# A change to a kernel

A Trainium2 kernel in raw Bass. Each change is traced through the code before it is run; then its result is given, and at the end why.

## The inputs

From the reference program:

~~~python
kernel_name = 'mk_early_fusion_embed_d1_tok_img1024_r4_0df3c2'
~~~

The reference program's inputs, by name, type and shape:

~~~text
x: float32 [4, 3, 96, 96]
x_txt: int32 [4, 512]
L0_tok_cls_token: float32 [1, 1, 256]
L0_tok_cls_pos_embedding: float32 [1, 1, 256]
L0_tok_ln1_g: float32 [768]
L0_tok_ln1_b: float32 [768]
L0_tok_W: float32 [768, 256]
L0_tok_bias: float32 [256]
L0_tok_ln2_g: float32 [256]
L0_tok_ln2_b: float32 [256]
L0_txt_t0: float32 [5000, 256]
L0_txt_t1: float32 [10000, 64]
L0_txt_t2: float32 [10000, 16]
L0_txt_w0: float32 [256, 256]
L0_txt_w1: float32 [64, 256]
L0_txt_w2: float32 [16, 256]
L0_attn_A_log: float32 [256, 16]
L0_attn_D_param: float32 [256]
L0_attn_W_B: float32 [16, 256]
L0_attn_W_C: float32 [16, 256]
L0_attn_W_delta: float32 [256, 256]
L0_attn_b_delta: float32 [256]
L0_ffn_router_w: float32 [8, 256]
L0_ffn_expert_bias: float32 [8]
L0_ffn_w1: float32 [8, 512, 256]
L0_ffn_w3: float32 [8, 512, 256]
L0_ffn_w2: float32 [8, 256, 512]
L0_ffn_sw1: float32 [2, 512, 256]
L0_ffn_sw3: float32 [2, 512, 256]
L0_ffn_sw2: float32 [2, 256, 512]
~~~

## The kernel

This version passes the check below. Parts that the changes do not touch are left out, as marked.

~~~python
import math
from contextlib import ExitStack
import numpy as np
import concourse.bass as bass
from concourse import mybir
FP32 = mybir.dt.float32
BF16 = mybir.dt.bfloat16
I32 = mybir.dt.int32
U32 = mybir.dt.uint32
ALU = mybir.AluOpType
ACT = mybir.ActivationFunctionType
AX = mybir.AxisListType
P = 128
B = 4
IMG, CH, PATCH = 96, 3, 16
HP = IMG // PATCH
NPATCH = HP * HP
PDIM = CH * PATCH * PATCH
PC = PDIM // P
D = 256
DH = D // P
TXT = 512
KT = TXT // P
NIMG = NPATCH + 1
L = NIMG + TXT
TILES = KT + 1
NT = B * TILES
N = 16
R = P // N
GROUPS = D // R
LC = (L + 1) // 2
LP = 2 * LC
HID = 512
E = 8
NSH = 2
TOPK = 2
KD = D // P
KH = HID // P
CUTS = (0, 5000, 15000, 25000)
DIMS = (256, 64, 16)
ECOLS = sum(DIMS)
NOWHERE = 100000.0
# ... lines 43 to 48 stand in the diff
SLOTS = 8
def tile_rows(k):
# ... lines 51 to 85 stand in the diff
def embed_scan_moe(nc, a):
    before, beside, after = schedule()
    order = {}
    for x in before + [y for p in beside for y in p] + after:
        if x[0] in USES_BANK:
# ... lines 91 to 97 stand in the diff
    def turn_of(x):
        return order[x] // 2 + 1
    ctx = ExitStack()
    with ctx:
        def sem(name):
            return ctx.enter_context(nc.semaphore(name))
        def sb(name, shape, dt=FP32, where=ctx):
            return where.enter_context(nc.sbuf_tensor(name, shape, dt))
        h_all = sb("h_all", [P, NT, D])
        x2_all = sb("x2_all", [P, NT, D])
        ident = sb("ident", [P, P])
        ones = sb("ones", [P, P])
# ... lines 110 to 112 left out
        logit = sb("logit", [P, NT, E])
# ... lines 114 to 137 left out
        rstd = sb("rstd", [P, TILES])
# ... lines 139 to 143 left out
        gated = sb("gated", [P, NSH * KH, L], where=shared_mem)
        x2T = sb("x2T", [P, KD, L], where=shared_mem)
        tanh_h = sb("tanh_h", [P, 2, WC], where=shared_mem)
        silu_h = sb("silu_h", [P, 2, WC], where=shared_mem)
        flat = gated[:, :, :].rearrange("p a b -> p (a b)")
        pair = 2 * NPATCH
        patches = flat[0:pair, 0:2 * PDIM].rearrange("p (m c) -> p m c", m=2)
        w_tok = flat[:, 2 * PDIM:2 * PDIM + PC * D].rearrange("p (c d) -> p c d", c=PC)
        pT = flat[:, 2 * PDIM + PC * D:2 * PDIM + PC * D + 2 * PC * pair].rearrange("p (m c t) -> p m c t", m=2, c=PC)
        scan_mem = ExitStack()
        parts = sb("parts", [P, 2, 3, DH, LP], BF16, scan_mem)
        stack = sb("stack", [96, 2, 2 * 4, LP], BF16, scan_mem)
        xT = sb("xT", [P, 2, DH, LP], where=scan_mem)
        zed = sb("zed", [P, DH, LP], where=scan_mem)
        aux = sb("aux", [P, DH, LP], where=scan_mem)
        Bn = sb("Bn", [P, 2, LP], where=scan_mem)
        Cn = sb("Cn", [P, 2, LP], where=scan_mem)
# ... lines 161 to 164 left out
        xn = rows[:, 0:TILES * D].rearrange("p (k c) -> p k c", k=TILES)
        eT = sb("eT", [P, 2, 3, P], where=scan_mem)
# ... lines 167 to 170 left out
        b_delta = sb("b_delta", [P, DH], where=scan_mem)
# ... lines 172 to 181 left out
        g1 = sb("g1", [P, PC], where=scan_mem)
# ... lines 183 to 188 left out
        himg = sb("himg", [pair, 2, D], where=scan_mem)
        istat = sb("istat", [pair, 2, 6], where=scan_mem)
        imv = sb("imv", [pair, 2], where=scan_mem)
# ... lines 192 to 208 left out
        sorted_x = nc.dram_tensor("sorted_x", (RT * P, D), FP32).ap()
# ... lines 210 to 220 left out
        rows_in = [sem(f"rows_in{b}") for b in range(B)]
        stack_in = [sem(f"stack_in{h}") for h in range(DH)]
        zero_out = sem("zero_out")
        bank_full = [sem("bank_full0"), sem("bank_full1")]
        bank_free = [sem("bank_free0"), sem("bank_free1")]
# ... lines 226 to 240 stand in the diff
        part1 = sem("part1")
        rest1 = sem("rest1")
        part2 = sem("part2")
        part3 = sem("part3")
        sel_ready = sem("sel_ready")
        a_ready = sem("a_ready")
        spread_delta = sem("spread_delta")
        spread_dx = sem("spread_dx")
# ... lines 249 to 263 stand in the diff
        act_done = sem("act_done")
        both_ready = sem("both_ready")
        rank_ready = sem("rank_ready")
        gap_ready = sem("gap_ready")
# ... lines 268 to 274 stand in the diff
        up_done = sem("up_done")
        rsilu_ready = sem("rsilu_ready")
# ... lines 277 to 281 left out
        y_out = [sem("y_out0"), sem("y_out1")]
        back_in = [sem(f"back_in{i}") for i in range(4)]
# ... lines 284 to 289 stand in the diff
            for G, items in enumerate(beside):
                visit_scan(G)
                for x in items:
                    visit(x)
            for x in after:
                visit(x)
        def group(G):
            b, g = divmod(G, GROUPS)
# ... lines 298 to 305 stand in the diff
            sp.dma_start(patches, a["patches"].rearrange("(m p) c -> p m c", m=2)).then_inc(image_in, 16)
            sp.dma_start(ident[:, :], a["ident"]).then_inc(image_in, 16)
            sp.dma_start(g1[:, :], a["ln1_g"]).then_inc(image_in, 16)
            sp.dma_start(b1[:, :], a["ln1_b"]).then_inc(image_in, 16)
            sp.dma_start(w_tok, a["W"].rearrange("(c p) d -> p c d", p=P)).then_inc(image_in, 16)
            for dst, src in ((w_emb[:, :, :], a["w_emb"]),
                             (tok_bias[:, :], a["tok_bias"]),
                             (g2, a["ln2_g"].to_broadcast([pair, D])),
                             (b2, a["ln2_b"].to_broadcast([pair, D])),
# ... lines 315 to 317 left out
                             (b_delta[:, :], a["b_delta"]), (d_par[:, :], a["d_par"]),
# ... lines 319 to 322 left out
                sp.dma_start(dst, src).then_inc(const_in, 16)
            for dst, src in ((w1s, a["sw1"]), (w3s, a["sw3"]), (w2s, a["sw2"]),
# ... lines 325 to 349 stand in the diff
                    sp.wait_ge(xgt_full, j - 1)
                sp.dma_start(xg[:, j % 2, :], sorted_x[j * P:(j + 1) * P, :]).then_inc(xg_in[j % 2], 16)
            for t in range(NT):
                b, k = divmod(t, TILES)
                n, c0 = tile_rows(k)
                sp.wait_ge(result_ready, t + 1)
                sp.dma_start(a["out"][b, c0:c0 + n, :], h_all[0:n, t, :]).then_inc(out_done[t % 4], 16)
            for i in range(4):
                sp.wait_ge(out_done[i], 16 * (NT // 4))
        @block.gpsimd
        def _(pool):
            nc.gpsimd.memset(minus_half[:, :], -0.5)
            nc.gpsimd.memset(rows[:, :], 0.0).then_inc(rows_zero, 1)
            pool.wait_ge(rows_zero, 1)
            def scan_part(G):
# ... lines 365 to 381 stand in the diff
                        pool.wait_ge(local_ready, 1)
                    for k in range(KT):
                        c0 = 0
                        for t in range(3):
                            pool.indirect_dma_start(
                                erow[:, k, c0:c0 + DIMS[t]], None, a[f"t{t}"],
# ... lines 388 to 403 stand in the diff
            for t in range(NT):
                n, _ = tile_rows(t % TILES)
                for k in range(TOPK):
                    pool.indirect_dma_start(
                        sorted_x, bass.IndirectOffsetOnAxis(ap=slot[k][0:n, t:t + 1], axis=0),
                        x2_all[0:n, t, :], None).then_inc(scattered, 16)
            pool.wait_ge(y_out[0], 16 * ((RT + 1) // 2))
            pool.wait_ge(y_out[1], 16 * (RT // 2))
            for t in range(NT):
                n, _ = tile_rows(t % TILES)
# ... lines 414 to 420 left out
        def _(pe):
            def enter(x):
                n = order[x]
                if n >= 2:
                    pe.wait_ge(bank_free[n % 2], n // 2)
                return fill[n % 2]
            def leave(x, ins):
                ins.then_inc(bank_full[bank_of(x)], 1)
            def scan_part(G):
# ... lines 430 to 436 stand in the diff
                        pe.wait_ge(decay_ready, G)
                    for c in range(2):
                        last = nc.tensor.matmul(p_delta[:, c, :], sel[:, i, :], stack[:, 0, 4 * h + j, c * LC:(c + 1) * LC],
# ... lines 440 to 443 left out
                    for c in range(2):
                        last = nc.tensor.matmul(p_dx[:, c, :], sel[:, i, :], stack[:, 1, 4 * h + j, c * LC:(c + 1) * LC],
                                                start=True, stop=True)
                    last.then_inc(spread_dx, 1)
                if 6 <= G < NG + 4 and G % 4 == 2:
                    q = G // 4 - 1
                    b, h, i, _ = group(4 * q)
# ... lines 451 to 459 left out
            def item(x):
# ... lines 461 to 469 left out
                elif kind == "immul":
# ... lines 471 to 476 left out
                    leave(x, nc.tensor.matmul(f[0:pair, 0:D], ones[0:1, 0:pair], tok_bias[:, :], start=False, stop=True))
                elif kind == "etrans":
                    b, k = x[1:]
                    f = enter(x)
                    if k == 0:
                        pe.wait_ge(rows_in[b], 16 * 3 * KT)
                    nc.tensor.transpose(f[:, 0:P], erow[:, k, 0:P], ident[:, :])
                    nc.tensor.transpose(f[:, P:2 * P], erow[:, k, P:2 * P], ident[:, :])
                    leave(x, nc.tensor.transpose(f[0:ECOLS - D, 2 * P:3 * P], erow[:, k, D:ECOLS], ident[:, :]))
# ... lines 486 to 492 stand in the diff
                                              start=False, stop=True))
                elif kind == "place":
# ... lines 495 to 497 left out
                    nc.tensor.matmul(f[0:NIMG, 0:D], shift[:, b % 2, :], himg[:, b // 2, :], start=True, stop=False)
                    leave(x, nc.tensor.matmul(f[0:NIMG, 0:D], cls_put[:, :], cls[:, :], start=False, stop=True))
                elif kind == "xtrans":
                    b, k = x[1:]
                    n, _ = tile_rows(k)
                    f = enter(x)
                    pe.wait_ge(xn_ready, b + 1)
                    for h in range(DH):
                        last = nc.tensor.transpose(f[:, h * P:h * P + n], xn[0:n, k, h * P:(h + 1) * P], ident[0:n, 0:n])
                    leave(x, last)
# ... lines 508 to 514 stand in the diff
                    leave(x, last)
                elif kind == "bcproj":
                    b, w, c = x[1:]
                    f = enter(x)
                    for k in range(KD):
                        last = nc.tensor.matmul(f[:, 0:LC], w_bc[:, k, w, :],
                                                xT[:, b % 2, k, c * LC:(c + 1) * LC], start=(k == 0), stop=(k == KD - 1))
                    leave(x, last)
                elif kind == "ytrans":
                    b, k = x[1:]
                    n, c0 = tile_rows(k)
                    f = enter(x)
                    pe.wait_ge(y_ready, DH * (b + 1))
# ... lines 528 to 530 left out
                elif kind == "x2trans":
                    b, k = x[1:]
                    n, _ = tile_rows(k)
                    f = enter(x)
                    pe.wait_ge(x2_ready, b + 1)
                    for h in range(DH):
                        last = nc.tensor.transpose(f[:, h * P:h * P + n], x2_all[0:n, b * TILES + k, h * P:(h + 1) * P],
                                                   ident[0:n, 0:n])
                    leave(x, last)
# ... lines 540 to 546 stand in the diff
                            nc.tensor.matmul(f[0:n, k * E:(k + 1) * E], x2T[:, h, c0:c0 + n], router[:, h, :],
                                             start=(h == 0), stop=False)
                        last = nc.tensor.matmul(f[0:n, k * E:(k + 1) * E], ones[0:1, 0:n], ebias[:, :], start=False, stop=True)
                    leave(x, last)
                elif kind == "hidden":
                    b, j, c = x[1:]
                    e, m = divmod(j, KH)
# ... lines 554 to 556 left out
                    for w, o in ((w1s, 0), (w3s, WC)):
                        for k in range(KD):
                            last = nc.tensor.matmul(f[:, o:o + WC], w[:, k, e, m * P:(m + 1) * P],
                                                    x2T[:, k, c * WC:(c + 1) * WC], start=(k == 0), stop=(k == KD - 1))
                    leave(x, last)
                elif kind == "down":
# ... lines 563 to 569 stand in the diff
                                                start=(j == 0), stop=(j == NSH * KH - 1))
                    leave(x, last)
                elif kind == "route":
                    pe.wait_ge(both_ready, 1)
                    m = both[:, :, :].rearrange("p t e -> p (t e)")
                    nc.tensor.matmul(psum[:, 0, 0:NT * E], before_me[:, :], m, start=True, stop=True)
                    nc.tensor.matmul(psum[:, 1, 0:NT * E], ones[:, :], m, start=True, stop=True).then_inc(rank_ready, 1)
            pe.wait_ge(image_in, 16 * IMAGE_LOADS)
            places(scan_part, item)
            def xtrans(j):
                pe.wait_ge(xg_in[j % 2], 16 * (j // 2 + 1))
                if j:
                    pe.wait_ge(xgT_ready, j)
                for h in range(KD):
                    last = nc.tensor.transpose(psum[:, 0, h * P:(h + 1) * P], xg[:, j % 2, h * P:(h + 1) * P], ident[:, :])
                last.then_inc(xgt_full, 1)
# ... lines 586 to 603 left out
            def down(j):
                pe.wait_ge(rgT_ready, j + 1)
                if j:
                    pe.wait_ge(ry_ready, j)
                ex = pe.value_load(tile_expert[0:1, j:j + 1], min_val=0, max_val=E - 1)
                for m in range(KH):
                    last = nc.tensor.matmul(psum[:, 7, 0:D], rgT[:, j % 2, m, :], w2r[:, m, bass.ds(ex, 1), :],
                                            start=(m == 0), stop=(m == KH - 1))
                last.then_inc(down_done, 1)
# ... lines 613 to 624 left out
        def _(act):
            steps = [0]
            def link(ins):
                steps[0] += 1
                ins.then_inc(act_done, 1)
                act.wait_ge(act_done, steps[0])
            def full(x):
                act.wait_ge(bank_full[bank_of(x)], turn_of(x))
# ... lines 633 to 637 left out
            def scan_part(G):
                if G < NG:
# ... lines 640 to 643 left out
                    nc.scalar.activation(decay[:, G % 2, :].rearrange("p (c t) -> p c t", c=2), p_delta, ACT.Exp,
                                         scale=a_neg[:, G % GROUPS:G % GROUPS + 1]).then_inc(decay_ready, 1)
            def item(x):
                kind = x[0]
                if kind == "etrans":
# ... lines 649 to 671 stand in the diff
                    f = full(x)
# ... lines 673 to 737 stand in the diff
                    nc.scalar.activation(gate[1][:, :], gate[1][:, :], ACT.Exp).then_inc(gap_exp, 1)
            places(scan_part, item)
            for j in range(RT + 1):
                if j < RT:
# ... lines 742 to 744 left out
                    nc.scalar.copy(xgT[:, j % 2, :, :].rearrange("p c t -> p (c t)"), psum[:, 0, 0:D]).then_inc(xgT_ready, 1)
                if j >= 1:
                    if j >= 2:
# ... lines 748 to 751 left out
                        nc.scalar.copy(ry[:, y % 2, :], psum[:, 7, 0:D]).then_inc(ry_ready, 1)
# ... lines 753 to 762 left out
            nc.scalar.copy(ry[:, y % 2, :], psum[:, 7, 0:D]).then_inc(ry_ready, 1)
# ... lines 764 to 766 left out
        def _(dve):
            steps = [0]
            def link(ins):
                steps[0] += 1
                ins.then_inc(dve_done, 1)
                dve.wait_ge(dve_done, steps[0])
            def full(x):
# ... lines 774 to 785 stand in the diff
                lo, hi = CUTS[t], CUTS[t + 1]
                link(v.tensor_scalar(inside[:, t, :], ids_f[:, :], float(lo), None, ALU.is_ge))
                link(v.scalar_tensor_tensor(inside[:, t, :], ids_f[:, :], float(hi), inside[:, t, :], ALU.is_lt, ALU.mult))
                link(v.scalar_tensor_tensor(local_f[:, t, :], ids_f[:, :], float(lo) + NOWHERE, inside[:, t, :],
# ... lines 790 to 800 stand in the diff
                    v.tensor_tensor(ring[:, G % SLOTS, :].rearrange("p (c t) -> p c t", c=2), p_dx,
                                    Bn[:, b % 2, :].rearrange("p (c t) -> p c t", c=2), ALU.mult).then_inc(bx_ready, 1)
                if 1 <= G <= NG:
# ... lines 804 to 807 left out
                    v.tensor_tensor_scan(r, decay[:, s % 2, :], r, 0.0, ALU.mult, ALU.add).then_inc(state_ready, 1)
                if 2 <= G <= NG + 1:
# ... lines 810 to 812 left out
                    v.tensor_tensor(r, r, Cn[:, (s // GROUPS) % 2, :], ALU.mult).then_inc(hc_ready, 1)
                if G >= 19 and (G - 19) % 16 == 0:
                    n = (G - 19) // 16
# ... lines 816 to 829 stand in the diff
                for k in range(TILES):
# ... lines 831 to 836 stand in the diff
                                           ALU.subtract, ALU.mult)
                return last
            def item(x):
                kind = x[0]
                if kind == "image":
# ... lines 842 to 847 left out
                    link(v.bn_aggr(imv[:, :], istat[:, :, :].rearrange("p a b -> p (a b)")))
                    v.tensor_scalar(var_eps[0:pair, 0:1], imv[:, 1:2], EPS, None, ALU.add).then_inc(var_ready, 1)
                    dve.wait_ge(rstd_ready, norms[x])
                    v.tensor_scalar(patches[:, m, :], patches[:, m, :], imv[:, 0:1], rstd[0:pair, 0:1],
                                    ALU.subtract, ALU.mult).then_inc(patch_ready, 1)
                elif kind == "imtrans":
# ... lines 854 to 861 stand in the diff
                    m = x[1]
                    f = full(x)
                    link(v.bn_stats(istat[:, 0, :], f[0:pair, 0:D]))
# ... lines 865 to 930 stand in the diff
                    link(v.tensor_reduce(top[k][:, :], src[:, :, :], AX.X, ALU.max))
                    link(v.tensor_tensor(pick[k][:, :, :], src[:, :, :], top[k][:, :].unsqueeze(2).to_broadcast([P, NT, E]),
                                         ALU.is_equal))
                    link(v.tensor_tensor(pick[k][:, :, :], pick[k][:, :, :], desc[:, :, :], ALU.mult))
                    link(v.tensor_reduce(first_of[:, :], pick[k][:, :, :], AX.X, ALU.max))
                    link(v.tensor_tensor(pick[k][:, :, :], desc[:, :, :], first_of[:, :].unsqueeze(2).to_broadcast([P, NT, E]),
                                         ALU.is_equal))
                    if k == 0:
                        link(v.scalar_tensor_tensor(work[:, :, :], pick[0][:, :, :], -3e38, logit[:, :, :], ALU.mult, ALU.add))
                        src = work
                v.tensor_tensor(gate[1][:, :], top[1][:, :], top[0][:, :], ALU.subtract).then_inc(gap_ready, 1)
                link(v.tensor_tensor(both[:, :, :], pick[0][:, :, :], pick[1][:, :, :], ALU.add))
                v.tensor_tensor(both[:, :, :], both[:, :, :], valid[:, :].unsqueeze(2).to_broadcast([P, NT, E]),
                                ALU.mult).then_inc(both_ready, 1)
# ... lines 945 to 970 left out
                dve.sem_inc(slots_ready, 1)
            places(scan_part, item)
            for j in range(RT + 1):
                if j < RT:
# ... lines 975 to 978 left out
                    v.tensor_tensor(rgate[:, j % 2, :], rsilu[:, j % 2, :], psum[:, 3 + j % 2, :], ALU.mult).then_inc(rgate_ready, 1)
# ... lines 980 to 983 left out
            for t in range(NT):
                n, _ = tile_rows(t % TILES)
# ... lines 986 to 988 left out
                v.scalar_tensor_tensor(h_all[0:n, t, :], back[0:n, t % 4, 1, :], gate[1][0:n, t:t + 1], h_all[0:n, t, :],
                                       ALU.mult, ALU.add).then_inc(result_ready, 1)
# ... lines 991 to 1082 left out
~~~

## The check

Each version is built for the chip and then run in the instruction-level simulator with its race detector on. The run must end, and the outputs must be finite and agree with the reference within bounds. A version can fail by a data race, a semaphore race, a deadlock, NaN or inf, wrong values, a read of memory that it has not written, or a refusal by the build. The simulator fills memory that was never written with NaN and refuses most reads of bytes that still belong to an earlier tile.

## Change 1, to the kernel above

~~~diff
--- before.py
+++ after.py
@@ -43,6 +43,7 @@
 EPS = 1e-5
 WC = L // 3
 NWC = 3
+NG = B * GROUPS
 TOKENS = B * L
 RT = (TOPK * TOKENS + E * (P - 1)) // P
 CT = (TOKENS + P - 1) // P
@@ -51,35 +52,58 @@
     return (NIMG, 0) if k == 0 else (P, NIMG + (k - 1) * P)
 def schedule():
     def embed(b):
-        return [("gather", b)] + [x for k in range(KT) for x in (("etrans", b, k), ("embed", b, k))] + [("place", b), ("ln1", b)]
-    def project(b):
-        return ([("xtrans", b, k) for k in range(TILES)] + [("zproj", b, h, c) for h in range(DH) for c in range(2)]
-                + [("soft", b)] + [("bcproj", b, w, c) for w in range(2) for c in range(2)] + [("split", b)])
-    def mix(b):
-        return [("ytrans", b, k) for k in range(TILES)] + [("ln2", b)]
+        out = [("etrans", b, 0)]
+        for k in range(KT):
+            out += [("etrans", b, k + 1)] * (k + 1 < KT) + [("embed", b, k)]
+        return out + [("place", b)]
+    def xtrans(b):
+        return [("xtrans", b, k) for k in range(TILES)]
+    def zproj(b):
+        return [("zproj", b, h, c) for h in range(DH) for c in range(2)]
+    def bcproj(b):
+        return [("bcproj", b, w, c) for w in range(2) for c in range(2)]
+    def ytrans(b):
+        return [("ytrans", b, k) for k in range(TILES)]
     def second(b):
         return [("x2trans", b, k) for k in range(TILES)] + [("logits", b)]
     def hidden(b):
         return [("hidden", b, j, c) for j in range(NSH * KH) for c in range(NWC)]
     def down(b):
         return [("down", b, k) for k in range(TILES)]
-    before = [("gather", 0), ("image", 0), ("imtrans", 0), ("immul", 0), ("image2", 0),
-              ("image", 1), ("imtrans", 1), ("immul", 1), ("image2", 1)] + embed(0)[1:] + project(0)
-    beside = [[] for _ in range(B * GROUPS + 8)]
+    soft = [("abs",), ("exp",), ("log",), ("delta",), ("part1", 0), ("part2", 0), ("dx",), ("part1", 1), ("part2", 1)]
+    before = ([("gather", 0)] + [(x, m) for m in range(2) for x in ("image", "imtrans", "immul", "image2")]
+              + embed(0) + [("stats1", 0), ("norm1", 0)] + xtrans(0) + zproj(0) + [(x[0], 0) + x[1:] for x in soft[:4]]
+              + bcproj(0) + [(x[0], 0) + x[1:] for x in soft[4:]] + [("gather", 1)])
+    beside = [[] for _ in range(NG + 8)]
     def spread(items, first, last):
         for n, x in enumerate(items):
             beside[first + n * (last - first) // len(items)].append(x)
     for b in range(B):
         o = b * GROUPS
+        if b > 1:
+            spread(down(b - 2), o, o + 10)
+        if b:
+            spread(ytrans(b - 1), o + 4, o + 7)
         if b + 1 < B:
-            spread(embed(b + 1), o, o + 10)
-            spread(project(b + 1), o + 13, o + 26)
+            n = b + 1
+            spread(embed(n), o, o + 4)
+            beside[o + 5].append(("stats1", n))
+            beside[o + 6].append(("norm1", n))
+            spread(xtrans(n), o + 7, o + 9)
+            spread(zproj(n), o + 9, o + 11)
+            spread(bcproj(n), o + 12, o + 15)
+            for x, at in zip(soft, (12, 13, 14, 16, 16, 18, 19, 20, 22)):
+                beside[o + at].append((x[0], n) + x[1:])
+        if b + 2 < B:
+            beside[o + 10].append(("gather", b + 2))
         if b:
-            spread(mix(b - 1), o + 5, o + 9)
-            spread(second(b - 1), o + 11, o + 15)
-            spread(hidden(b - 1), o + 15, o + 30)
-            spread(down(b - 1), o + 31, o + 32)
-    after = mix(B - 1) + second(B - 1) + [("route",)] + hidden(B - 1) + down(B - 1)
+            beside[o + 7].append(("stats2", b - 1))
+            beside[o + 8].append(("norm2", b - 1))
+            spread(second(b - 1), o + 10, o + 13)
+            spread(hidden(b - 1), o + 13, o + 31)
+    spread(down(B - 2), NG, NG + 3)
+    after = (ytrans(B - 1) + [("stats2", B - 1), ("norm2", B - 1)] + second(B - 1) + [("route",)]
+             + hidden(B - 1) + down(B - 1))
     return before, beside, after
 USES_BANK = ("imtrans", "immul", "etrans", "embed", "place", "xtrans", "zproj", "bcproj", "ytrans",
              "x2trans", "logits", "hidden", "down")
@@ -91,7 +115,7 @@
             order[x] = len(order)
     norms = {}
     for x in before + [y for p in beside for y in p] + after:
-        if x[0] in ("image", "immul", "ln1", "ln2"):
+        if x[0] in ("image", "immul", "stats1", "stats2"):
             norms[x] = len(norms) + 1
     def bank_of(x):
         return order[x] % 2
@@ -226,15 +250,10 @@
         zeroed = sem("zeroed")
         local_ready = sem("local_ready")
         rows_zero = sem("rows_zero")
-        eT_ready = sem("eT_ready")
-        h_ready = sem("h_ready")
         patch_ready = sem("patch_ready")
         pT_ready = sem("pT_ready")
         himg_ready = sem("himg_ready")
         xn_ready = sem("xn_ready")
-        xT_ready = sem("xT_ready")
-        z_ready = sem("z_ready")
-        bc_ready = sem("bc_ready")
         log_ready = sem("log_ready")
         delta_ready = sem("delta_ready")
         dx_ready = sem("dx_ready")
@@ -249,15 +268,14 @@
         decay_ready = sem("decay_ready")
         bx_ready = sem("bx_ready")
         state_ready = sem("state_ready")
+        abs_ready = sem("abs_ready")
+        exp_ready = sem("exp_ready")
+        silu_ready = sem("silu_ready")
         hc_ready = sem("hc_ready")
         summed = sem("summed")
         y_ready = sem("y_ready")
-        h2_ready = sem("h2_ready")
         x2_ready = sem("x2_ready")
-        x2T_ready = sem("x2T_ready")
-        logit_ready = sem("logit_ready")
         tanh_ready = sem("tanh_ready")
-        gated_ready = sem("gated_ready")
         var_ready = sem("var_ready")
         rstd_ready = sem("rstd_ready")
         dve_done = sem("dve_done")
@@ -268,7 +286,6 @@
         gap_exp = sem("gap_exp")
         slots_ready = sem("slots_ready")
         scattered = sem("scattered")
-        h_final = sem("h_final")
         xg_in = [sem("xg_in0"), sem("xg_in1")]
         xgt_full = sem("xgt_full")
         xgT_ready = sem("xgT_ready")
@@ -284,6 +301,14 @@
         out_done = [sem(f"out_done{i}") for i in range(4)]
         result_ready = sem("result_ready")
         block = ctx.enter_context(nc.Block())
+        def taken(eng, x):
+            eng.wait_ge(bank_free[bank_of(x)], turn_of(x))
+        def all_taken(eng, *last):
+            for x in last:
+                taken(eng, x)
+        def read_by_pe(eng, *last):
+            for x in last:
+                eng.wait_ge(bank_full[bank_of(x)], turn_of(x))
         def places(visit_scan, visit):
             for x in before:
                 visit(x)
@@ -298,8 +323,8 @@
             h, g = divmod(g, GROUPS // DH)
             i, j = divmod(g, 4)
             return b, h, i, j
-        NG = B * GROUPS
         IMAGE_LOADS, CONST_LOADS = 5, 20
+        RESTACKS = 3 * 4
         @block.sync
         def _(sp):
             sp.dma_start(ids[:, :], a["ids"]).then_inc(ids_in, 16)
@@ -325,25 +350,24 @@
                              (tile_marks, a["tile_marks"]), (tile_ids, a["tile_ids"]), (keep, a["keep"])):
                 sp.dma_start(dst[tuple([slice(None)] * len(dst.shape))], src).then_inc(shared_in, 16)
             sp.wait_ge(zeroed, 1)
-            for j in range(RT):
-                sp.dma_start(sorted_x[j * P:(j + 1) * P, :], h_all[:, 0, :]).then_inc(zero_out, 16)
+            sp.dma_start(sorted_x.rearrange("(j p) d -> p j d", p=P),
+                         x2_all[:, 0, :].unsqueeze(1).to_broadcast([P, RT, D])).then_inc(zero_out, 16)
             for b in range(B):
                 for h in range(DH):
-                    for v in range(2):
-                        sp.wait_ge(part3, 2 * b + v + 1)
-                        if b:
-                            sp.wait_ge(spread_dx, (b - 1) * GROUPS + (h + 1) * GROUPS // DH)
-                        for q in range(3):
-                            for j in range(4):
-                                sp.dma_start(stack[32 * q:32 * q + 32, v, 4 * h + j, :],
-                                             parts[32 * j:32 * j + 32, v, q, h, :]).then_inc(stack_in[h], 16)
+                    sp.wait_ge(part3, 2 * (b + 1))
+                    if b:
+                        sp.wait_ge(spread_dx, (b - 1) * GROUPS + (h + 1) * GROUPS // DH)
+                    for q in range(3):
+                        for j in range(4):
+                            sp.dma_start(stack[32 * q:32 * q + 32, :, 4 * h + j, :],
+                                         parts[32 * j:32 * j + 32, :, q, h, :]).then_inc(stack_in[h], 16)
             sp.wait_ge(x2_ready, B)
-            sp.wait_ge(h2_ready, NT)
+            all_taken(sp, ("ytrans", B - 1, TILES - 2), ("ytrans", B - 1, TILES - 1))
             sp.wait_ge(summed, NG // 4)
             for w, src in ((w1r, a["w1"]), (w3r, a["w3"]), (w2r, a["w2"])):
                 for e in range(E):
                     sp.dma_start(w[:, :, e, :], src[:, :, e, :]).then_inc(routed_in, 16)
-            sp.wait_ge(h_final, NT)
+            all_taken(sp, ("down", B - 1, TILES - 2), ("down", B - 1, TILES - 1))
             sp.wait_ge(scattered, 16 * TOPK * NT)
             for j in range(RT):
                 if j >= 2:
@@ -365,17 +389,14 @@
                 pass
             def item(x):
                 if x in norms:
-                    rows_, cols_ = (2 * NPATCH, 1) if x[0] in ("image", "immul") else (P, TILES)
+                    rows_, cols_ = (pair, 1) if x[0] in ("image", "immul") else (P, TILES)
                     pool.wait_ge(var_ready, norms[x])
                     nc.gpsimd.tensor_tensor(rstd[0:rows_, 0:cols_], var_eps[0:rows_, 0:cols_],
                                             minus_half[0:rows_, 0:cols_], ALU.pow).then_inc(rstd_ready, 1)
                 elif x[0] == "gather":
                     b = x[1]
                     if b:
-                        last = ("xtrans", b - 1, TILES - 1)
-                        first = ("xtrans", b - 1, TILES - 2)
-                        pool.wait_ge(bank_full[bank_of(first)], turn_of(first))
-                        pool.wait_ge(bank_full[bank_of(last)], turn_of(last))
+                        read_by_pe(pool, ("xtrans", b - 1, TILES - 2), ("xtrans", b - 1, TILES - 1))
                         nc.gpsimd.memset(rows[:, :], 0.0).then_inc(rows_zero, 1)
                         pool.wait_ge(rows_zero, b + 1)
                     else:
@@ -388,16 +409,15 @@
                                 bass.IndirectOffsetOnAxis(ap=local[:, t, b * KT + k:b * KT + k + 1], axis=0),
                                 bounds_check=CUTS[t + 1] - CUTS[t] - 1, oob_is_err=False).then_inc(rows_in[b], 16)
                             c0 += DIMS[t]
-                elif x[0] == "split":
-                    b = x[1]
-                    for v in range(2):
-                        pool.wait_ge(part1, 2 * b + v + 1)
-                        if v:
-                            pool.wait_ge(part3, 2 * b + 1)
-                        nc.gpsimd.tensor_tensor(aux[:, :, :], zed[:, :, :], parts[:, v, 0, :, :], ALU.subtract).then_inc(rest1, 1)
-                        pool.wait_ge(rest1, 2 * b + v + 1)
-                        pool.wait_ge(part2, 2 * b + v + 1)
-                        nc.gpsimd.tensor_tensor(parts[:, v, 2, :, :], aux[:, :, :], parts[:, v, 1, :, :], ALU.subtract).then_inc(part3, 1)
+                elif x[0] == "part1":
+                    b, v = x[1:]
+                    pool.wait_ge(part1, 2 * b + v + 1)
+                    nc.gpsimd.tensor_tensor(aux[:, :, :], zed[:, :, :], parts[:, v, 0, :, :], ALU.subtract).then_inc(rest1, 1)
+                elif x[0] == "part2":
+                    b, v = x[1:]
+                    pool.wait_ge(rest1, 2 * b + v + 1)
+                    pool.wait_ge(part2, 2 * b + v + 1)
+                    nc.gpsimd.tensor_tensor(parts[:, v, 2, :, :], aux[:, :, :], parts[:, v, 1, :, :], ALU.subtract).then_inc(part3, 1)
             places(scan_part, item)
             pool.wait_ge(slots_ready, 1)
             pool.wait_ge(zero_out, 16 * RT)
@@ -430,7 +450,7 @@
                 if G < NG:
                     b, h, i, j = group(G)
                     if G % (GROUPS // DH) == 0:
-                        pe.wait_ge(stack_in[h], 16 * 24 * (b + 1))
+                        pe.wait_ge(stack_in[h], 16 * RESTACKS * (b + 1))
                     if G == 0:
                         pe.wait_ge(sel_ready, 1)
                     if G:
@@ -486,7 +506,7 @@
                 elif kind == "embed":
                     b, k = x[1:]
                     f = enter(x)
-                    pe.wait_ge(eT_ready, b * KT + k + 1)
+                    taken(pe, ("etrans", b, k))
                     nc.tensor.matmul(f[:, 0:D], eT[:, k % 2, 0, :], w_emb[:, 0, :], start=True, stop=False)
                     nc.tensor.matmul(f[:, 0:D], eT[:, k % 2, 1, :], w_emb[:, 1, :], start=False, stop=False)
                     leave(x, nc.tensor.matmul(f[:, 0:D], eT[0:ECOLS - D, k % 2, 2, :], w_emb[0:ECOLS - D, 2, :],
@@ -508,7 +528,7 @@
                 elif kind == "zproj":
                     b, h, c = x[1:]
                     f = enter(x)
-                    pe.wait_ge(xT_ready, TILES * (b + 1))
+                    all_taken(pe, ("xtrans", b, TILES - 2), ("xtrans", b, TILES - 1))
                     for k in range(KD):
                         last = nc.tensor.matmul(f[:, 0:LC], w_delta[:, k, h * P:(h + 1) * P],
                                                 xT[:, b % 2, k, c * LC:(c + 1) * LC], start=(k == 0), stop=(k == KD - 1))
@@ -540,7 +560,7 @@
                 elif kind == "logits":
                     b = x[1]
                     f = enter(x)
-                    pe.wait_ge(x2T_ready, TILES * (b + 1))
+                    all_taken(pe, ("x2trans", b, TILES - 2), ("x2trans", b, TILES - 1))
                     for k in range(TILES):
                         n, c0 = tile_rows(k)
                         for h in range(KD):
@@ -563,7 +583,7 @@
                     b, k = x[1:]
                     n, c0 = tile_rows(k)
                     f = enter(x)
-                    pe.wait_ge(gated_ready, NSH * KH * NWC * (b + 1))
+                    all_taken(pe, ("hidden", b, NSH * KH - 1, NWC - 2), ("hidden", b, NSH * KH - 1, NWC - 1))
                     for j in range(NSH * KH):
                         e, m = divmod(j, KH)
                         last = nc.tensor.matmul(f[0:n, 0:D], gated[:, j, c0:c0 + n], w2s[:, m, e, :],
@@ -649,23 +669,16 @@
                     b, k = x[1:]
                     f = full(x)
                     if k >= 2:
-                        y = ("embed", b, k - 2)
-                        act.wait_ge(bank_full[bank_of(y)], turn_of(y))
+                        read_by_pe(act, ("embed", b, k - 2))
                     nc.scalar.copy(eT[:, k % 2, 0:2, :].rearrange("p c t -> p (c t)"), f[:, 0:2 * P])
-                    nc.scalar.copy(eT[0:ECOLS - D, k % 2, 2, :], f[0:ECOLS - D, 2 * P:3 * P]).then_inc(eT_ready, 1)
-                    act.wait_ge(eT_ready, b * KT + k + 1)
-                    act.sem_inc(bank_free[bank_of(x)], 1)
+                    nc.scalar.copy(eT[0:ECOLS - D, k % 2, 2, :], f[0:ECOLS - D, 2 * P:3 * P]).then_inc(bank_free[bank_of(x)], 1)
                 elif kind in ("embed", "place"):
                     b = x[1]
                     k = 1 + x[2] if kind == "embed" else 0
                     n, _ = tile_rows(k)
                     f = full(x)
                     act.wait_ge(zeroed, 1)
-                    if b == 0 and k == 1:
-                        act.wait_ge(zero_out, 16 * RT)
-                    link(nc.scalar.copy(h_all[0:n, b * TILES + k, :], f[0:n, 0:D]))
-                    act.sem_inc(h_ready, 1)
-                    act.sem_inc(bank_free[bank_of(x)], 1)
+                    nc.scalar.copy(h_all[0:n, b * TILES + k, :], f[0:n, 0:D]).then_inc(bank_free[bank_of(x)], 1)
                 elif kind == "xtrans":
                     b, k = x[1:]
                     n, c0 = tile_rows(k)
@@ -673,65 +686,63 @@
                     if b >= 2 and k == 0:
                         act.wait_ge(y_ready, DH * (b - 1))
                         act.wait_ge(dx_ready, b - 1)
-                    link(nc.scalar.copy(xT[:, b % 2, :, c0:c0 + n],
-                                        f[:, 0:2 * P].rearrange("p (h t) -> p h t", h=2)[:, :, 0:n]))
-                    act.sem_inc(xT_ready, 1)
-                    act.sem_inc(bank_free[bank_of(x)], 1)
+                    nc.scalar.copy(xT[:, b % 2, :, c0:c0 + n],
+                                   f[:, 0:2 * P].rearrange("p (h t) -> p h t", h=2)[:, :, 0:n]).then_inc(bank_free[bank_of(x)], 1)
                 elif kind == "zproj":
                     b, h, c = x[1:]
                     f = full(x)
                     if b and h == 0 and c == 0:
                         act.wait_ge(part3, 2 * b)
-                    link(nc.scalar.activation(zed[:, h, c * LC:(c + 1) * LC], f[:, 0:LC], ACT.Identity,
-                                              bias=b_delta[:, h:h + 1]))
-                    act.sem_inc(bank_free[bank_of(x)], 1)
-                elif kind == "soft":
-                    link(nc.scalar.activation(aux[:, :, :], zed[:, :, :], ACT.Abs))
-                    link(nc.scalar.activation(aux[:, :, :], aux[:, :, :], ACT.Exp, scale=-1.0))
+                    nc.scalar.activation(zed[:, h, c * LC:(c + 1) * LC], f[:, 0:LC], ACT.Identity,
+                                         bias=b_delta[:, h:h + 1]).then_inc(bank_free[bank_of(x)], 1)
+                elif kind == "abs":
+                    b = x[1]
+                    all_taken(act, ("zproj", b, 1, 0), ("zproj", b, 1, 1))
+                    nc.scalar.activation(aux[:, :, :], zed[:, :, :], ACT.Abs).then_inc(abs_ready, 1)
+                elif kind == "exp":
+                    act.wait_ge(abs_ready, x[1] + 1)
+                    nc.scalar.activation(aux[:, :, :], aux[:, :, :], ACT.Exp, scale=-1.0).then_inc(exp_ready, 1)
+                elif kind == "log":
+                    act.wait_ge(exp_ready, x[1] + 1)
                     nc.scalar.activation(aux[:, :, :], aux[:, :, :], ACT.Ln, bias=1.0).then_inc(log_ready, 1)
                 elif kind == "bcproj":
                     b, w, c = x[1:]
                     f = full(x)
                     if b >= 2:
                         act.wait_ge(hc_ready, (b - 1) * GROUPS)
-                    link(nc.scalar.copy((Bn, Cn)[w][:, b % 2, c * LC:(c + 1) * LC], f[:, 0:LC]))
-                    act.sem_inc(bc_ready, 1)
-                    act.sem_inc(bank_free[bank_of(x)], 1)
-                elif kind == "split":
-                    b = x[1]
-                    for v in range(2):
-                        act.wait_ge((delta_ready, dx_ready)[v], b + 1)
-                        if b:
-                            for h in range(DH):
-                                act.wait_ge(stack_in[h], 16 * 24 * b)
-                        nc.scalar.copy(parts[:, v, 0, :, :], zed[:, :, :]).then_inc(part1, 1)
-                        act.wait_ge(rest1, 2 * b + v + 1)
-                        nc.scalar.copy(parts[:, v, 1, :, :], aux[:, :, :]).then_inc(part2, 1)
+                    nc.scalar.copy((Bn, Cn)[w][:, b % 2, c * LC:(c + 1) * LC], f[:, 0:LC]).then_inc(bank_free[bank_of(x)], 1)
+                elif kind == "part1":
+                    b, v = x[1:]
+                    act.wait_ge((delta_ready, dx_ready)[v], b + 1)
+                    if b and v == 0:
+                        for h in range(DH):
+                            act.wait_ge(stack_in[h], 16 * RESTACKS * b)
+                    nc.scalar.copy(parts[:, v, 0, :, :], zed[:, :, :]).then_inc(part1, 1)
+                elif kind == "part2":
+                    b, v = x[1:]
+                    act.wait_ge(rest1, 2 * b + v + 1)
+                    nc.scalar.copy(parts[:, v, 1, :, :], aux[:, :, :]).then_inc(part2, 1)
                 elif kind == "x2trans":
                     b, k = x[1:]
                     n, c0 = tile_rows(k)
                     f = full(x)
                     if b and k == 0:
-                        act.wait_ge(gated_ready, NSH * KH * NWC * b)
-                    link(nc.scalar.copy(x2T[:, :, c0:c0 + n],
-                                        f[:, 0:2 * P].rearrange("p (h t) -> p h t", h=2)[:, :, 0:n]))
-                    act.sem_inc(x2T_ready, 1)
-                    act.sem_inc(bank_free[bank_of(x)], 1)
+                        read_by_pe(act, ("hidden", b - 1, NSH * KH - 1, NWC - 2), ("hidden", b - 1, NSH * KH - 1, NWC - 1))
+                    nc.scalar.copy(x2T[:, :, c0:c0 + n],
+                                   f[:, 0:2 * P].rearrange("p (h t) -> p h t", h=2)[:, :, 0:n]).then_inc(bank_free[bank_of(x)], 1)
                 elif kind == "logits":
                     b = x[1]
                     f = full(x)
                     act.wait_ge(zeroed, 1)
                     nc.scalar.copy(logit[0:NIMG, b * TILES, :], f[0:NIMG, 0:E])
-                    link(nc.scalar.copy(logit[:, b * TILES + 1:(b + 1) * TILES, :],
-                                        f[:, E:TILES * E].rearrange("p (k e) -> p k e", e=E)))
-                    act.sem_inc(logit_ready, 1)
-                    act.sem_inc(bank_free[bank_of(x)], 1)
+                    nc.scalar.copy(logit[:, b * TILES + 1:(b + 1) * TILES, :],
+                                   f[:, E:TILES * E].rearrange("p (k e) -> p k e", e=E)).then_inc(bank_free[bank_of(x)], 1)
                 elif kind == "hidden":
                     b, j, c = x[1:]
                     f = full(x)
                     n = (b * NSH * KH + j) * NWC + c
                     if n >= 2:
-                        act.wait_ge(gated_ready, n - 1)
+                        act.wait_ge(silu_ready, n - 1)
                     nc.scalar.activation(tanh_h[:, n % 2, :], f[:, 0:WC], ACT.Tanh, scale=0.5).then_inc(tanh_ready, 1)
                 elif kind == "route":
                     act.wait_ge(gap_ready, 1)
@@ -774,12 +785,6 @@
                 dve.wait_ge(bank_full[bank_of(x)], turn_of(x))
                 return fill[bank_of(x)]
             v = nc.vector
-            v.memset(h_all[:, 0, :], 0.0).then_inc(zeroed, 1)
-            for b in range(1, B):
-                v.memset(h_all[:, b * TILES, :], 0.0)
-            v.memset(logit[:, :, :], 0.0)
-            v.memset(ones[:, :], 1.0)
-            link(v.memset(xT[:, :, :, L:LP], 0.0))
             dve.wait_ge(ids_in, 16)
             link(v.tensor_copy(ids_f[:, :], ids[:, :]))
             for t in range(3):
@@ -790,11 +795,17 @@
                                             ALU.subtract, ALU.mult))
                 link(v.tensor_scalar(local_f[:, t, :], local_f[:, t, :], NOWHERE, None, ALU.add))
             v.tensor_copy(local[:, :, :], local_f[:, :, :]).then_inc(local_ready, 1)
+            for b in range(B):
+                v.memset(h_all[:, b * TILES, :], 0.0)
+            v.memset(x2_all[:, 0, :], 0.0)
+            v.memset(logit[:, :, :], 0.0)
+            v.memset(ones[:, :], 1.0)
+            v.memset(xT[:, :, :, L:LP], 0.0).then_inc(zeroed, 1)
             def scan_part(G):
                 if G < NG:
                     b, h, i, j = group(G)
                     if G % GROUPS == 0:
-                        dve.wait_ge(bc_ready, 4 * (b + 1))
+                        all_taken(dve, ("bcproj", b, 1, 0), ("bcproj", b, 1, 1))
                     dve.wait_ge(spread_dx, G + 1)
                     if G >= SLOTS:
                         dve.wait_ge(summed, (G - SLOTS) // 4 + 1)
@@ -816,14 +827,11 @@
                     b, h = divmod(n, DH)
                     dve.wait_ge(summed, 4 * (n + 1))
                     if b:
-                        y = ("ytrans", b - 1, TILES - 1)
-                        z = ("ytrans", b - 1, TILES - 2)
-                        dve.wait_ge(bank_full[bank_of(y)], turn_of(y))
-                        dve.wait_ge(bank_full[bank_of(z)], turn_of(z))
+                        read_by_pe(dve, ("ytrans", b - 1, TILES - 2), ("ytrans", b - 1, TILES - 1))
                     v.scalar_tensor_tensor(yT[:, h, :].rearrange("p (c t) -> p c t", c=2),
                                            xT[:, b % 2, h, :].rearrange("p (c t) -> p c t", c=2), d_par[:, h:h + 1], p_y,
                                            ALU.mult, ALU.add).then_inc(y_ready, 1)
-            def norm(dst, src, turn):
+            def stats(src):
                 for k in range(TILES):
                     last = v.bn_stats(stat[:, k, :], src[:, k, :])
                 link(last)
@@ -831,6 +839,7 @@
                     last = v.bn_aggr(mv[:, k, :], stat[:, k, :])
                 link(last)
                 v.tensor_scalar(var_eps[:, :], mv[:, :, 1], EPS, None, ALU.add).then_inc(var_ready, 1)
+            def norm(dst, src, turn):
                 dve.wait_ge(rstd_ready, turn)
                 for k in range(TILES):
                     last = v.tensor_scalar(dst[:, k, :], src[:, k, :], mv[:, k, 0:1], rstd[:, k:k + 1],
@@ -854,8 +863,9 @@
                     m = x[1]
                     f = full(x)
                     src = f[:, 0:PC * pair].rearrange("p (c t) -> p c t", c=PC)
-                    link(v.tensor_tensor(pT[:, m, :, :], src, g1[:, :].unsqueeze(2).to_broadcast([P, PC, pair]), ALU.mult))
-                    dve.sem_inc(bank_free[bank_of(x)], 1)
+                    v.tensor_tensor(pT[:, m, :, :], src, g1[:, :].unsqueeze(2).to_broadcast([P, PC, pair]),
+                                    ALU.mult).then_inc(bank_free[bank_of(x)], 1)
+                    taken(dve, x)
                     v.tensor_tensor(pT[:, m, :, :], pT[:, m, :, :], b1[:, :].unsqueeze(2).to_broadcast([P, PC, pair]),
                                     ALU.add).then_inc(pT_ready, 1)
                 elif kind == "immul":
@@ -865,66 +875,67 @@
                     link(v.bn_aggr(imv[:, :], istat[:, 0, :]))
                     v.tensor_scalar(var_eps[0:pair, 0:1], imv[:, 1:2], EPS, None, ALU.add).then_inc(var_ready, 1)
                     dve.wait_ge(rstd_ready, norms[x])
-                    link(v.tensor_scalar(himg[:, m, :], f[0:pair, 0:D], imv[:, 0:1], rstd[0:pair, 0:1], ALU.subtract, ALU.mult))
-                    dve.sem_inc(bank_free[bank_of(x)], 1)
+                    v.tensor_scalar(himg[:, m, :], f[0:pair, 0:D], imv[:, 0:1], rstd[0:pair, 0:1],
+                                    ALU.subtract, ALU.mult).then_inc(bank_free[bank_of(x)], 1)
                 elif kind == "image2":
                     m = x[1]
+                    taken(dve, ("immul", m))
                     dve.wait_ge(const_in, 16 * CONST_LOADS)
                     link(v.tensor_tensor(himg[:, m, :], himg[:, m, :], g2, ALU.mult))
                     link(v.tensor_tensor(himg[:, m, :], himg[:, m, :], b2, ALU.add))
                     v.tensor_tensor(himg[:, m, :], himg[:, m, :], pos, ALU.add).then_inc(himg_ready, 1)
-                elif kind == "ln1":
-                    b = x[1]
-                    dve.wait_ge(h_ready, TILES * (b + 1))
-                    norm(xn, h_all[:, b * TILES:(b + 1) * TILES, :], norms[x]).then_inc(xn_ready, 1)
-                elif kind == "soft":
+                elif kind == "stats1":
+                    b = x[1]
+                    all_taken(dve, ("embed", b, KT - 1), ("place", b))
+                    stats(h_all[:, b * TILES:(b + 1) * TILES, :])
+                elif kind == "norm1":
+                    b = x[1]
+                    norm(xn, h_all[:, b * TILES:(b + 1) * TILES, :], norms[("stats1", b)]).then_inc(xn_ready, 1)
+                elif kind == "delta":
                     b = x[1]
                     dve.wait_ge(log_ready, b + 1)
                     v.scalar_tensor_tensor(zed[:, :, :], zed[:, :, :], 0.0, aux[:, :, :], ALU.max, ALU.add).then_inc(delta_ready, 1)
-                elif kind == "split":
+                elif kind == "dx":
                     b = x[1]
                     dve.wait_ge(rest1, 2 * b + 1)
-                    dve.wait_ge(delta_ready, b + 1)
+                    dve.wait_ge(part3, 2 * b + 1)
                     v.tensor_tensor(zed[:, :, :], zed[:, :, :], xT[:, b % 2, :, :], ALU.mult).then_inc(dx_ready, 1)
                 elif kind == "ytrans":
                     b, k = x[1:]
                     n, _ = tile_rows(k)
                     f = full(x)
                     t = b * TILES + k
-                    link(v.tensor_tensor(h_all[0:n, t, :], h_all[0:n, t, :], f[0:n, 0:D], ALU.add))
-                    dve.sem_inc(h2_ready, 1)
-                    dve.sem_inc(bank_free[bank_of(x)], 1)
-                elif kind == "ln2":
+                    v.tensor_tensor(h_all[0:n, t, :], h_all[0:n, t, :], f[0:n, 0:D], ALU.add).then_inc(bank_free[bank_of(x)], 1)
+                elif kind == "stats2":
+                    b = x[1]
+                    all_taken(dve, ("ytrans", b, TILES - 2), ("ytrans", b, TILES - 1))
+                    stats(h_all[:, b * TILES:(b + 1) * TILES, :])
+                elif kind == "norm2":
                     b = x[1]
                     norm(x2_all[:, b * TILES:(b + 1) * TILES, :],
-                         h_all[:, b * TILES:(b + 1) * TILES, :], norms[x]).then_inc(x2_ready, 1)
+                         h_all[:, b * TILES:(b + 1) * TILES, :], norms[("stats2", b)]).then_inc(x2_ready, 1)
                 elif kind == "hidden":
                     b, j, c = x[1:]
                     f = full(x)
                     n = (b * NSH * KH + j) * NWC + c
                     dve.wait_ge(tanh_ready, n + 1)
                     if b and j == 0 and c == 0:
-                        y = ("down", b - 1, TILES - 1)
-                        z = ("down", b - 1, TILES - 2)
-                        dve.wait_ge(bank_full[bank_of(y)], turn_of(y))
-                        dve.wait_ge(bank_full[bank_of(z)], turn_of(z))
-                    link(v.scalar_tensor_tensor(silu_h[:, n % 2, :], tanh_h[:, n % 2, :], 1.0, f[:, 0:WC], ALU.add, ALU.mult))
-                    link(v.scalar_tensor_tensor(gated[:, j, c * WC:(c + 1) * WC], f[:, WC:2 * WC], 0.5, silu_h[:, n % 2, :],
-                                                ALU.mult, ALU.mult))
-                    dve.sem_inc(gated_ready, 1)
-                    dve.sem_inc(bank_free[bank_of(x)], 1)
+                        read_by_pe(dve, ("down", b - 1, TILES - 2), ("down", b - 1, TILES - 1))
+                    v.scalar_tensor_tensor(silu_h[:, n % 2, :], tanh_h[:, n % 2, :], 1.0, f[:, 0:WC],
+                                           ALU.add, ALU.mult).then_inc(silu_ready, 1)
+                    dve.wait_ge(silu_ready, n + 1)
+                    v.scalar_tensor_tensor(gated[:, j, c * WC:(c + 1) * WC], f[:, WC:2 * WC], 0.5, silu_h[:, n % 2, :],
+                                           ALU.mult, ALU.mult).then_inc(bank_free[bank_of(x)], 1)
                 elif kind == "down":
                     b, k = x[1:]
                     n, _ = tile_rows(k)
                     f = full(x)
                     t = b * TILES + k
-                    link(v.tensor_tensor(h_all[0:n, t, :], h_all[0:n, t, :], f[0:n, 0:D], ALU.add))
-                    dve.sem_inc(h_final, 1)
-                    dve.sem_inc(bank_free[bank_of(x)], 1)
+                    v.tensor_tensor(h_all[0:n, t, :], h_all[0:n, t, :], f[0:n, 0:D], ALU.add).then_inc(bank_free[bank_of(x)], 1)
                 elif kind == "route":
                     route()
             def route():
-                dve.wait_ge(logit_ready, B)
+                taken(dve, ("logits", B - 1))
                 dve.wait_ge(shared_in, 16 * 6)
                 src = logit
                 for k in range(TOPK):
~~~

### Trace

1. The diff, in order.
- Constants: `NG` moves to module level.
- `schedule()`: items are split (`stats/norm`, `abs/exp/log/delta`, `part1/part2/dx`), and `gather`, `hidden` and `down` are re-timed.
- `norms`: keyed by `stats1`/`stats2`.
- Semaphores: `eT_ready`, `h_ready`, `xT_ready`, `z_ready`, `bc_ready`, `h2_ready`, `x2T_ready`, `logit_ready`, `gated_ready`, `h_final` go. `abs_ready`, `exp_ready`, `silu_ready` come. Helpers `taken`, `all_taken`, `read_by_pe` are added.
- SP: one broadcast DMA clears `sorted_x` from `x2_all[:, 0, :]`. Restack DMAs carry both values, so `RESTACKS = 12`. End waits use `bank_free`.
- Pool: `split` becomes `part1`/`part2`.
- PE: `stack_in` thresholds and `taken` waits.
- ACT: releases sit on the copy itself; the `zero_out` wait goes.
- DVE: memsets move after the id work and include `x2_all[:, 0, :]`; norms, `dx`, `hidden` and `down` are reworked.

2. Sizes. `L = 37 + 512 = 549`, `GROUPS = 256/8 = 32`, `NG = 128`, `TOKENS = 2196`, and `RT = (4392 + 1016)//128 = 42`. `TILES = 5`, `KT = 4`.

3. Does a bank release identify its use? `order` alternates banks and `turn_of` is `order//2 + 1`. PE `enter` waits `bank_free[n % 2] >= n//2` before fill n, so the next release on that bank cannot come before the previous one. Different releasing engines therefore cannot substitute for each other. The last two items of a kind cover both banks, which makes `all_taken` cover every earlier item. Closed by `pe.wait_ge(bank_free[n % 2], n // 2)`.

4. Do the split items meet in order? For `n = b + 1` the offsets are abs 12, exp 13, log 14, delta 16, part1 16, part2 18, dx 19, part1 20, part2 22. `zproj` lies in 9..10, before abs.
- `dx` overwrites `zed` after `rest1 >= 2b+1` and `part3 >= 2b+1`; `rest1` follows Pool's read, and Pool had waited for ACT's `part1` copy.
- For v=1, `aux` is rewritten after `part1 >= 2b+2`, which ACT issues and completes behind its v=0 `part2` copy on its FIFO.
- The next `zproj` waits `part3 >= 2b`.
The chain closes.

5. Restack counts. Each h receives 3 * 4 = 12 DMAs per batch, 192 increments. PE waits `16 * RESTACKS * (b + 1)`: 192 at b=0, 768 at b=3. ACT waits `16 * RESTACKS * b` before rewriting `parts`. Restacking batch b, half h waits `spread_dx >= (b-1)*32 + 16(h+1)`; for b=1, h=0 that is 16. The source partitions are dim 0, 32 rows, and both values are free-dimension steps. This closes.

6. Are stats, ytrans and y ordered? For n=2b-1 the DVE scan step is `G = 19 + 16(2b-1) = 32b + 3`. `ytrans(b-1)` starts at o+4, after it. The `stats2` at o+7 waits both last ytrans releases. `norm2` at o+8 follows `norm1` at o+6, so the shared `mv` and `rstd` are not mixed. The last y is at G = 131, within `NG + 8 = 136` places. This closes.

7. Hidden and down. `silu_ready` becomes n+1 after item n; ACT waits n-1 before rewriting the `tanh_h` slot of n-2. Gated is released with the bank and `down` waits both last hidden banks. `down(0)` occupies 64..73 and `hidden(1)` begins at 77, guarded by `read_by_pe`. At the tail `down(2)` is 128..130, before `after`. This closes.

8. Gather. `gather(1)` follows batch 0's work and `gather(2)` is at 10, after `xtrans(1)` at 7..8; both wait for those reads before clearing `rows`. Closed by the `read_by_pe(pool, ...)` line.

9. Initial memory. All memsets precede `.then_inc(zeroed, 1)` on the last, and DVE is a strict FIFO. ACT waits `zeroed` before writing `h_all` or `logit`; SP waits it before reading `x2_all`. PE's first printed use of `ones` is in `immul`, which needs DVE-produced `pT`; the wait lines there are left out. No failure is established.

10. The clear DMA: destination `[128, 42, 256]`, source `[128, 1→42, 256]` with step 0. The Trainium skill's DMA page lets a source repeat, and the destination names each element once. The operand is legal.

11. Can `norm2(0)` at G=40 overwrite `x2_all[:, 0, :]` while that DMA still reads it? No printed DVE wait names `zero_out`, and ACT's former wait is gone. An indirect chain exists: DVE at G=40 has waited `spread_dx >= 41`; PE issued those after `stack_in[0] >= 192`; those restack DMAs were issued by SP behind the clear. The Trainium skill's DMA page says that within one queue of one SDMA engine, a later completed descriptor guarantees the earlier one has finished reading, though not writing. The clear has 128 partitions and the restacks 32, both spreading over 16 engines. The hazard is against a read, so this chain orders it on the chip. Whether the race detector credits it is not shown, so a small doubt stays.

12. Who counts `zero_out`? Before the change the loop `for j in range(RT)` issued 42 DMAs, each `.then_inc(zero_out, 16)`: 672. Now one DMA, outside any loop, gives 16. The ACT waiter is removed, but Pool's remains as an unchanged context line:
`pool.wait_ge(slots_ready, 1)`
`pool.wait_ge(zero_out, 16 * RT)`
This asks for 672 while the printed increment reaches 16. Could another line add 656? No other printed line increments it, and the old loop supplied exactly 672.

13. Consequence. Pool stops after `places`, before the scatters. `scattered` stays 0, so `sp.wait_ge(scattered, 16 * TOPK * NT)`, needing 640, holds SP. No `xg_in` follows, PE's `xtrans(0)` waits for 16, and ACT and DVE wait behind it. No timing frees them.

14. Weighing. Schedule, bank turns, restacks and norm splits close. The `x2_all` reuse is a possible race, ordered by queue reads in step 11. The `zero_out` threshold is certain on every schedule: 16 against 672. The forecast is a hang at Pool's wait once the scan and shared-expert work are done.

Verdict before the run: it deadlocks (chance of passing: 3 in 100).

### Result

The version deadlocked.

~~~text
DeadlockException: Deadlock detected!
simulate(): machine quiescent with 14 timeline(s) still parked — deadlock:
  Core 0: PL is stuck at I-582 (RegisterMove, just before kernel.py:427): zero_out (Sem111) is 16 and must be >= 672. Everything found on this core that adds to it has run; SP I-85 (DMACopy, kernel.py:353) is the last in program order.
  Core 0: DVE is stuck at I-10082 (EventSemaphore, just before kernel.py:990): rsilu_ready (Sem160) is 0 and must be >= 1. ACT I-7654 (Activation, kernel.py:770) would add 1, but comes 2 instructions after I-7652, where ACT is stuck; 41 more instructions would add to it.
  Core 0: PE is stuck at I-3257 (Matmult, kernel.py:604): xg_in0 (Sem155) is 0 and
~~~

## Trying a fix

Step 12 already found this fault. PL's line carries both numbers: `zero_out` is 16, which the single clear DMA supplies, and 672 is `16 * RT` with `RT = 42`. DVE's and PE's lines are the later waits of step 13; PE's is cut. Only Pool's threshold needs the new count.

~~~diff
--- before.py
+++ after.py
@@ -421,5 +421,5 @@
             places(scan_part, item)
             pool.wait_ge(slots_ready, 1)
-            pool.wait_ge(zero_out, 16 * RT)
+            pool.wait_ge(zero_out, 16)
             for t in range(NT):
                 n, _ = tile_rows(t % TILES)
~~~

The one clear DMA adds 16 and Pool now asks for exactly that, so the scatters start only after the whole clear has landed. No other printed wait names `zero_out`. The doubt is what the hang hid: the tail after the scatters was never run, and a race check that had credited no order between the clear's read of `x2_all[:, 0, :]` and `norm2` would likely have spoken earlier. Values are compared for the first time. Chance of passing: 84 in 100.

The patched version passed the check.

The run confirms that 16 is the count Pool's wait needs; it does not test a chip, where the patched version was not run. The patch cures the fault and gives up no overlap and no part of the change: Pool still waits for the whole clear before the scatters. The other side could be mended instead, by raising the increment on the one clear DMA to `16 * RT`, but that would keep a multiplier with no loop behind it.

## Why change 1 failed

The rule is arithmetic in the code: a wait for at least a count can pass only if the increments that run add up to it. Before the change the clear loop and the wait shared the factor `RT`, which kept them equal. The Trainium skill's DMA page says that the full increment means all the data has landed. A chip would hang on the failing version too; this was not run on a chip.

The trace in hindsight. Step 12 decided it, and step 13 followed the stall to `scattered`, where 16 * 2 * 20 = 640. Step 3 has a false sentence: the last two items of a kind do not always cover both banks. With b = 2 or 3, place o + 6 holds `("down", b - 2, 3)` ahead of `("ytrans", b - 1, 4)`, so `ytrans` 3 and 4 of that batch are two apart in `order` and use the same bank. Its conclusion still holds there, because PE's `enter` for that `down` waits for the release of `ytrans` 2 on the other bank before PE fills for `ytrans` 4. Step 7 gives 64..73 for `down(0)`, but its five items stand at 64, 66, 68, 70 and 72; this changes nothing. Neither slip touches the verdict. Step 9 rested partly on left-out wait lines.

Step 11's doubt about the race detector is answered by the patched version. It prints no DVE wait on `zero_out`, and it passed, so the detector did not object to the overwrite of `x2_all[:, 0, :]`. On the chip, the step's chain rests on queue order: within one queue of one DMA engine, a later packet's write comes after an earlier packet's read. Nothing is ordered across engines, so the chain also needs the restacks to use every engine that the clear used. Their slowest dimensions, 128 and 32, both give 16 engines, and the wait for 192 counts all of them.

To carry over. When a loop of DMAs is merged into one, multiply out the new total of its semaphore and compare it with every wait on that semaphore, including waits on other engines that the diff shows only as context. If the merged DMA reads a new source buffer, also find what orders that read before the buffer's next write.
